# A change to a kernel

A Trainium2 kernel in raw Bass for eight cores. Each change is traced through the code before it is run; then its result is given, and at the end why.

## The inputs

The reference program's inputs, by name, type and shape, before any split over the cores:

~~~text
L0_attn_x: float32 [4, 1024, 256]
L0_attn_g_norm: float32 [256]
L0_attn_Wq: float32 [256, 2048]
L0_attn_Wkv: float32 [256, 256]
L0_attn_Wout: float32 [2048, 256]
L0_attn_g_out: float32 [256]
L0_ffn_w_gate: int8 [256, 1024]
L0_ffn_w_up: int8 [256, 1024]
L0_ffn_w_down: int8 [1024, 256]
L0_ffn_s_gate: float32 [1024]
L0_ffn_s_up: float32 [1024]
L0_ffn_s_down: float32 [256]
~~~

## The kernel

This version passes the check below. Parts that the changes do not touch are left out, as marked.

~~~python
import concourse.bass as bass
from concourse import mybir
from contextlib import ExitStack
CORES = 8
def bass_mqa_postln_swiglu_core(nc, x, g_norm, w_q, w_kv, w_out, g_out,
                                w_gate, w_up, w_down, s_gate, s_up, s_down, out):
    F32, F32R, I8 = mybir.dt.float32, mybir.dt.float32r, mybir.dt.int8
    ALU, ACT, AX = mybir.AluOpType, mybir.ActivationFunctionType, mybir.AxisListType
    w_gate, w_up, w_down = (w.bitcast(I8) for w in (w_gate, w_up, w_down))
    P = 128
    T, D = x.shape
    OWN = out.shape[0]
    DH = w_kv.shape[1] // 2
    H = w_q.shape[1] // DH
    INTER = w_gate.shape[1]
    assert DH == P and D == 2 * P and T == 2 * OWN
    C = D // P
    NT, HT = T // P, OWN // P
    W = 2 * OWN
    UH = NT // 2
    PAIRS = H // 2
    STEPS = 2 * UH
    UNITS = PAIRS * STEPS
    NB = 4
    AHEAD = 2
    KO = INTER // P
    NF = 4
    LAG = 4
    B = 32
    QUADS = P // B
    TURNED = 2 * PAIRS - 5
    LN_EPS, L2_EPS, SCALE = 1e-5, 1e-12, 16.0
    Q_EPS = L2_EPS / (SCALE * SCALE)
    PASSES = ((0, 1), (1, 0), (0, 0))
    SPLIT = 3
    WHOLE = H - SPLIT
    ITEMS = WHOLE + 2 * SPLIT
    LAST = UNITS - SPLIT * UH
    FULL = UNITS - 4
    HQ = OWN // 2
    PT = HT // 2
    HALVES = 2
    AT_Q, AT_DEN_ODD, AT_Y_ODD, AT_Y_EVEN = 0, 1, 2, 6
    AT_SCALE, AT_TURN, AT_MOVED, AT_QT = (1, 2), (1, 2), (4, 6), (4, 7)
# ... lines 45 to 48 left out
    with ExitStack() as top:
        def sem(name):
            return top.enter_context(nc.semaphore(name))
        def sb(name, shape, dt, where=None):
            return (where or top).enter_context(nc.sbuf_tensor(name, shape, dt))
        ps_s = [top.enter_context(nc.psum_tensor(f"ps_s{i}", [P, W], F32)) for i in range(2)]
        ps_aux = top.enter_context(nc.psum_tensor("ps_aux", [P, W], F32))
        ps_out = top.enter_context(nc.psum_tensor("ps_out", [P, W], F32))
        ident = sb("ident", [P, P], F32)
        half_neg = sb("half_neg", [P, NT], F32)
        ln_eps, k_eps, q_eps = (sb(f"{n}_eps", [P, NT], F32) for n in ("ln", "k", "q"))
# ... lines 60 to 67 left out
        k_sumsq = sb("k_sumsq", [P, NT], F32)
        k_sumsq_eps = sb("k_sumsq_eps", [P, NT], F32)
        k_rnorms = sb("k_rnorms", [P, NT], F32)
# ... lines 71 to 88 left out
        den_parts = sb("den_parts", [P, 2, QUADS, HT], F32)
        den_kept = [nc.dram_tensor(f"den_kept{i}", [P, QUADS * HT], F32).ap() for i in range(2)]
# ... lines 91 to 103 left out
            k32 = sb("k32", [P, NT, DH], F32, early)
            k_sq = sb("k_sq", [P, NT, DH], F32, early)
# ... lines 106 to 108 left out
        wd = sb("w_down", [P, KO, D], F32R)
# ... lines 110 to 117 left out
        h32 = [sb(f"h32_{i}", [P, HQ], F32) for i in range(NF)]
# ... lines 119 to 125 left out
        wkv_hi, wkv_lo, wq_hi, wq_lo, wo_hi, wo_lo = map(sem, ("wkv_hi", "wkv_lo", "wq_hi", "wq_lo", "wo_hi", "wo_lo"))
        x_stats, x_mv, x_eps, x_rstd, x_hat = map(sem, ("x_stats", "x_mv", "x_eps", "x_rstd", "x_hat"))
        xt_mm, xt_hi, xt_lo = map(sem, ("xt_mm", "xt_hi", "xt_lo"))
        kv_mm, k_squared, v_hi, v_lo, v_joined, k_sum, k_eps_added, k_rnorm, k_normed = map(
            sem, ("kv_mm", "k_squared", "v_hi", "v_lo", "v_joined", "k_sum", "k_eps_added", "k_rnorm", "k_normed"))
        kt_mm, kt_hi, kt_lo = map(sem, ("kt_mm", "kt_hi", "kt_lo"))
        q_mm, q_squared, q_copied, q_sum, q_eps_added, q_rnorm, q_normed = map(
            sem, ("q_mm", "q_squared", "q_copied", "q_sum", "q_eps_added", "q_rnorm", "q_normed"))
        qt_mm, qt_hi, qt_lo = map(sem, ("qt_mm", "qt_hi", "qt_lo"))
        q_scaled, q_turned = map(sem, ("q_scaled", "q_turned"))
        sum_added, p_turned, den_summed, den_stored, den_moved = map(
            sem, ("sum_added", "p_turned", "den_summed", "den_stored", "den_moved"))
        qt_moved = [sem(f"qt_moved{hd}") for hd in range(2)]
        MOVED = 16 * QUADS
        s_mm, p_done, p_lo_done, pv_mm = map(sem, ("s_mm", "p_done", "p_lo_done", "pv_mm"))
        half_done, half_folded = map(sem, ("half_done", "half_folded"))
        a_done, p_summed = map(sem, ("a_done", "p_summed"))
        den_mm, den_sum, den_inv, ot_hi, ot_lo, y_mm, y_added = map(
            sem, ("den_mm", "den_sum", "den_inv", "ot_hi", "ot_lo", "y_mm", "y_added"))
        post_step, post_mv, post_eps, post_rstd, x2_done = map(
            sem, ("post_step", "post_mv", "post_eps", "post_rstd", "x2_done"))
        f_cast, x2t_mm, x2t_hi, x2t_lo = map(sem, ("f_cast", "x2t_mm", "x2t_hi", "x2t_lo"))
        gu_mm, silu_done, h_done, h_hi, down_mm = map(sem, ("gu_mm", "silu_done", "h_done", "h_hi", "down_mm"))
        y_scaled, y_sum, y_mv, y_eps, y_rstd, y_done, y_stored = map(
            sem, ("y_scaled", "y_sum", "y_mv", "y_eps", "y_rstd", "y_done", "y_stored"))
        h_lo = [sem(f"h_lo{u}") for u in range(HALVES * KO)]
        y_stats = [sem(f"y_stats{t}") for t in range(HT)]
        CONSTS, F_DMAS, F_CASTS = 6, 6, 6
        AT_START, AT_X = 11, (2, 4)
        def item_of(n):
            if n < LAST:
                return n // UH, n % UH
            return WHOLE + (n - LAST) // 2, (n - LAST) % 2
        def columns(e):
            if e < WHOLE:
                return slice(0, OWN)
            g = (e - WHOLE) // SPLIT
            return slice(g * HQ, (g + 1) * HQ)
        def head(e):
            return e if e < WHOLE else WHOLE + (e - WHOLE) % SPLIT
        def tiles(e):
            return range(columns(e).start // P, columns(e).stop // P)
        def bank(e):
            c = columns(e)
            return slice((e % 2) * OWN + c.start, (e % 2) * OWN + c.stop)
        def units_done(e):
            return UH * (e + 1) if e < WHOLE else LAST + 2 * (e - WHOLE + 1)
        def den_ps(e):
            start = 0 if e < WHOLE else OWN
            return ps_aux[:, start:start + P * len(tiles(e))].rearrange("p (t n) -> p t n", n=P)
        def y_ps(e):
            return ps_aux if e < ITEMS - 1 else ps_out
        def half(i):
            return slice(i * HT, (i + 1) * HT)
        def keys(i):
            return slice(i * OWN, (i + 1) * OWN)
        def x_tiles(g):
            return (x_own, x_other)[g // 2][:, (g % 2) * PT:(g % 2 + 1) * PT, :]
        def x_cols(g):
            return slice(g * HQ, (g + 1) * HQ)
        def xt_ps(g):
            return (ps_s[0], ps_aux)[g // 2][:, (g % 2) * OWN:(g % 2 + 1) * OWN].rearrange("p (c t) -> p c t", c=C)
        def q_step(k, hd=1):
            return hd + 1 if k == 0 else k + 2
        def q_sums(of, k, hd):
            return of[:, :] if k else of[:, :].rearrange("p (t h) -> p h t", h=2)[:, hd]
        def adds(e):
            return 2 * min(e, 2 * (PAIRS - 2))
        def by_pe(k):
            return k in (0, PAIRS - 1)
        def pe_turns(k, hd):
            return hd + 1 if k == 0 else 2 + hd + 1
        def dma_turns(k):
            return k if k < PAIRS - 1 else PAIRS - 2
        def q_blocks(hd):
            return q32[:, :].rearrange("p (t h j b) -> p h j t b", h=2, t=HT, b=B)[:, hd]
        def turned(hd):
            return q_turns[:, hd, :].rearrange("p (j t b) -> p j t b", j=QUADS, t=HT)
        def moved(hd):
            return qT32[:, hd, :].rearrange("p (i t b) -> p t i b", i=QUADS, t=HT)
        def by_tile(of):
            return of.rearrange("p (t i b) -> p t i b", t=HT, i=QUADS)
        def q_units(of, k, hd):
            return (of[:, :].rearrange("p (n d) -> p n d", d=DH) if k else
                    of[:, :].rearrange("p (t h d) -> p h t d", h=2, d=DH)[:, hd])
        def down_out(t):
            return (ps_out, ps_aux)[t // PT][:, (t % PT) * OWN:(t % PT) * OWN + D]
        def x2t_ps(g):
            return (ps_s[1], ps_aux)[g][:, OWN:W].rearrange("p (c t) -> p c t", c=C)
        def gate_up_ps(u, m):
            start = (u % 2) * OWN + m * HQ
            return ps_s[(u // 2) % 2][:, start:start + HQ]
        def chunk(u):
            return divmod(u, KO)
        block = top.enter_context(nc.Block())
        @block.sync
        def _(sp):
# ... lines 223 to 240 left out
            def wq_load(k):
                sp.wait_ge(wq_lo, k - 1)
                sp.dma_start(wq_raw[k % 2][:, :, :], wq_v[k]).then_inc(wq_loaded[k % 2], 16)
            def wo_load(k):
                sp.wait_ge(wo_lo, k - 1)
                sp.dma_start(wo_raw[k % 2][:, :, :], wo_v[k]).then_inc(wo_loaded[k % 2], 16)
            def q_move(k, hd):
# ... lines 248 to 250 left out
                for i in range(QUADS):
                    sp.dma_start(qT32[:, hd, i * P:(i + 1) * P],
                                 q_turns[i * B:(i + 1) * B, hd, :].rearrange("a (j n) -> a j n", j=QUADS)).then_inc(qt_moved[hd], 16)
            def den_move(e):
                sp.wait_ge(den_summed, e + 1)
                if e >= 2:
                    sp.wait_ge(den_sum, e - 1)
                sp.dma_start(den_kept[e % 2], den_quads[:, e % 2, :]).then_inc(den_stored, 16)
                sp.wait_ge(den_stored, 16 * (e + 1))
                for i in range(QUADS):
                    sp.dma_start(den_parts[:, e % 2, i, :], den_kept[e % 2][i * B:(i + 1) * B, :].rearrange("a (j t) -> j a t", j=QUADS)).then_inc(den_moved, 16)
            wq_load(2)
            wo_load(2)
            wq_load(3)
            for k in range(PAIRS - 2):
                if k >= 1:
                    den_move(2 * k - 1)
# ... lines 268 to 279 left out
        def _(pool):
            nc.gpsimd.memset(ident[:, :], 0.0).then_inc(const_ready, 1)
            nc.gpsimd.memset(half_neg[:, :], -0.5).then_inc(const_ready, 1)
            for to, eps in ((ln_eps, LN_EPS), (k_eps, L2_EPS), (q_eps, Q_EPS)):
                nc.gpsimd.memset(to[:, :], eps).then_inc(const_ready, 1)
            pool.wait_ge(const_ready, CONSTS - 1)
            nc.gpsimd.affine_select(out=ident[:, :], in_=ident[:, :], compare_op=ALU.not_equal, fill=1.0,
                                    base=0, pattern=[[-1, P]], channel_multiplier=1).then_inc(const_ready, 1)
            def rsqrt(to, eps_to, of, eps, cols, ready, added, done, value):
                n = cols.stop - cols.start
                pool.wait_ge(ready, value)
                nc.gpsimd.tensor_tensor(eps_to[:, cols], of, eps[:, 0:n], ALU.add).then_inc(added, 1)
                pool.wait_ge(added, value)
                nc.gpsimd.tensor_tensor(to[:, cols], eps_to[:, cols], half_neg[:, 0:n], ALU.pow).then_inc(done, 1)
            def x_rstds(g):
                tiles_g = slice(g * PT, (g + 1) * PT)
                rsqrt(rstd, var_eps, mv[:, tiles_g, 1], ln_eps, tiles_g, x_mv, x_eps, x_rstd, g + 1)
            def k_rsqrt(i):
                rsqrt(k_rnorms, k_sumsq_eps, k_sumsq[:, half(i)], k_eps, half(i), k_sum, k_eps_added, k_rnorm, i + 1)
            def q_rsqrt(k, hd=1):
                pool.wait_ge(q_sum, q_step(k, hd))
                n = NT if k else HT
                nc.gpsimd.tensor_tensor(q_sums(sumsq_eps, k, hd), q_sums(sumsq, k, hd), q_eps[:, 0:n], ALU.add).then_inc(q_eps_added, 1)
                pool.wait_ge(q_eps_added, q_step(k, hd))
                nc.gpsimd.tensor_tensor(q_sums(rnorm, k, hd), q_sums(sumsq_eps, k, hd), half_neg[:, 0:n], ALU.pow).then_inc(q_rnorm, 1)
            def wq_split(k):
                pool.wait_ge(wq_hi, k + 1)
                nc.gpsimd.tensor_tensor(wq[k % 2][1][:, :, :], wq_raw[k % 2][:, :, :], wq[k % 2][0][:, :, :], ALU.subtract).then_inc(wq_lo, 1)
            for g in range(2):
                x_rstds(g)
            for g in range(2, NT // PT):
                x_rstds(g)
            q_rsqrt(0, 0)
            q_rsqrt(0, 1)
            k_rsqrt(0)
            pool.wait_ge(q_normed, 2)
            wq_split(1)
            k_rsqrt(1)
            def last_unit(e):
                pool.wait_ge(a_done, adds(e) + 2)
                pool.wait_ge(p_done, UH * (e + 1))
                nc.gpsimd.dma_start(sum_a[:, :], p32[UH - 1][:, :], accum_op=ALU.add).then_inc(sum_added, 16)
            for k in range(PAIRS - 1):
                q_rsqrt(k + 1)
                if k < PAIRS - 2:
                    last_unit(2 * k)
                    last_unit(2 * k + 1)
            def row_rstds(g, i):
                cols = slice(g * PT, (g + 1) * PT)
                rsqrt(rstd, var_eps, mv[:, cols, 1], ln_eps, cols, post_mv, post_eps, post_rstd, 2 * g + i + 1)
            for g in range(HALVES):
                for i in range(2):
                    row_rstds(g, i)
            for t in range(HT):
                rsqrt(rstd, var_eps, mv[:, t:t + 1, 1], ln_eps, slice(t, t + 1), y_mv, y_eps, y_rstd, t + 1)
        @block.scalar
        def _(act):
            def wq_split(k):
                act.wait_ge(wq_loaded[k % 2], 16 * (k // 2 + 1))
                if k >= 2:
                    act.wait_ge(q_mm, k - 1)
                act.activation(wq[k % 2][0][:, :, :], wq_raw[k % 2][:, :, :], ACT.Copy).then_inc(wq_hi, 1)
            def wo_split(k):
                act.wait_ge(wo_loaded[k % 2], 16 * (k // 2 + 1))
                if k >= 2:
                    act.wait_ge(y_mm, 2 * (k - 1))
                act.activation(wo[k % 2][0][:, :, :], wo_raw[k % 2][:, :, :], ACT.Copy).then_inc(wo_hi, 1)
            def cast(i):
                if i < 4:
                    to, of = wg[i // 2][:, i % 2, :], wi8[i // 2][:, i % 2, :]
                else:
                    to, of = (w[:, (i - 4) * (KO // 2):(i - 3) * (KO // 2), :] for w in (wd, wd8))
                act.activation(to, of, ACT.Copy).then_inc(f_cast, 1)
            def x_evac(g):
                act.wait_ge(xt_mm, g + 1)
                for c in range(C):
                    ins = act.activation(xnT[0][:, c, x_cols(g)], xt_ps(g)[:, c, :], ACT.Copy, scale=g_col[:, c:c + 1])
                ins.then_inc(xt_hi, 1)
            def kv_evac(i, ps):
                act.wait_ge(kv_mm, i + 1)
                kv = ps[:, :].rearrange("p (t n) -> p t n", n=2 * DH)
                act.activation(k_sq[:, half(i), :], kv[:, :, 0:DH], ACT.Square).then_inc(k_squared, 1)
                act.activation(v[0][:, half(i), :], kv[:, :, DH:2 * DH], ACT.Copy).then_inc(v_hi, 1)
            def kt_evac(i, ps):
                act.wait_ge(kt_mm, i + 1)
                act.activation(kT[0][:, keys(i)], ps, ACT.Copy).then_inc(kt_hi, 1)
            def q_evac(k, ps):
                act.wait_ge(q_mm, k + 1)
                if k >= 2:
                    act.wait_ge(q_turned, 2 * (k - 1))
                for hd in range(1 if k else 2):
                    act.activation(q_units(q_sq, k, hd), q_units(ps, k, hd), ACT.Square).then_inc(q_squared, 1)
                if by_pe(k):
                    act.activation(q32[:, :].rearrange("p (u a j) -> p u a j", a=B, j=QUADS),
                                   ps[:, :].rearrange("p (u j a) -> p u a j", a=B, j=QUADS), ACT.Copy).then_inc(q_copied, 1)
                else:
                    act.activation(q32[:, :], ps[:, :], ACT.Copy).then_inc(q_copied, 1)
            def q_scale(k, hd):
                act.wait_ge(q_rnorm, q_step(k))
# ... lines 379 to 383 left out
            def qt_moved_evac(k, hd):
                act.wait_ge(qt_moved[hd], MOVED * dma_turns(k))
                act.activation(by_tile(qT[k % 2][0][:, hd, :]), moved(hd), ACT.Copy).then_inc(qt_hi, 1)
            def qt_evac(k, hd, ps):
                act.wait_ge(qt_mm, pe_turns(k, hd))
                act.activation(qT[k % 2][0][:, hd, :], ps, ACT.Copy).then_inc(qt_hi, 1)
            def exps(n):
                act.wait_ge(s_mm, n + 1)
                if n >= NB:
                    act.wait_ge(pv_mm, n + 1 - NB)
                    e, j = item_of(n - NB)
                    if e < 2 * (PAIRS - 2) and j == UH - 1:
                        act.wait_ge(sum_added, 16 * (e + 1))
                    elif e < WHOLE:
                        act.wait_ge(a_done, adds(e) + max(j, 1))
                    else:
                        act.wait_ge(half_done, e - WHOLE + 1)
                if n >= FULL:
                    act.activation(p32[n % NB][:, :], ps_s[n % 2][:, :], ACT.Exp, scale=SCALE).then_inc(p_done, 1)
                    return
                act.activation(p32[n % NB][:, :], ps_s[n % 2][:, :], ACT.Exp, scale=SCALE)
                act.activation(p_hi[n % NB][:, :], ps_s[n % 2][:, :], ACT.Exp, scale=SCALE).then_inc(p_done, 1)
            def out_split(e):
                act.wait_ge(pv_mm, units_done(e))
                if e >= 2:
                    act.wait_ge(y_mm, e - 1)
                act.activation(oT[e % 2][0][:, columns(e)], ps_out[:, bank(e)], ACT.Copy).then_inc(ot_hi, 1)
            act.dma_start(g_col[:, :], g_norm.rearrange("(c p) -> p c", p=P), allow_slow_non_contiguous=True).then_inc(g_loaded, 16)
            wq_split(0)
            act.wait_ge(g_loaded, 16)
            x_evac(0)
            act.wait_ge(wkv_loaded, 16)
            act.activation(wkv[0][:, :, :], wkv_raw[:, :, :], ACT.Copy).then_inc(wkv_hi, 1)
            x_evac(1)
            q_evac(0, ps_s[1])
            x_evac(2)
            kv_evac(0, ps_out)
            qt_evac(0, 0, ps_s[0][:, 0:OWN])
            x_evac(3)
            wq_split(1)
            qt_evac(0, 1, ps_s[1][:, OWN:W])
            kt_evac(0, ps_s[1][:, 0:OWN])
            kv_evac(1, ps_aux)
            exps(0)
            kt_evac(1, ps_out[:, OWN:W])
            exps(1)
            wo_split(0)
            for k in range(PAIRS - 2):
                for s in range(STEPS):
                    n = STEPS * k + s + AHEAD
                    if s == 0 and k >= 1:
                        out_split(2 * k - 1)
                    if s == 0 and k + 2 < PAIRS:
# ... lines 437 to 473 left out
            def x2_evac(g):
                act.wait_ge(x2t_mm, g + 1)
                act.activation(x2T[0][:, :, g * HQ:(g + 1) * HQ], x2t_ps(g), ACT.Copy).then_inc(x2t_hi, 1)
            def hidden_hi(u):
                g, o = chunk(u)
                act.wait_ge(h_done, u + 1)
                act.activation(h[0][:, o, g * HQ:(g + 1) * HQ], h32[u % NF][:, :], ACT.Copy).then_inc(h_hi, 1)
            x2_evac(0)
            out_split(ITEMS - 1)
            for u in range(HALVES * KO):
                if u == KO:
                    x2_evac(1)
                    hidden_hi(u - 1)
                act.wait_ge(gu_mm, u + 1)
                if u >= NF:
                    act.wait_ge(h_done, u - NF + 1)
                act.activation(silu[u % NF][:, :], gate_up_ps(u, 0), ACT.Silu, scale=sg_col[:, u % KO:u % KO + 1]).then_inc(silu_done, 1)
                if u % KO:
                    hidden_hi(u - 1)
            hidden_hi(HALVES * KO - 1)
        @block.vector
        def _(dve):
            def x_norm(g):
                dve.wait_ge(x_loaded[g], 16)
                for t in range(PT):
                    ins = nc.vector.bn_stats(stats[:, g * PT + t, :], x_tiles(g)[:, t, :])
                ins.then_inc(x_stats, 1)
                dve.wait_ge(x_stats, g + 1)
                for t in range(g * PT, (g + 1) * PT):
                    ins = nc.vector.bn_aggr(mv[:, t, :], stats[:, t, :])
                ins.then_inc(x_mv, 1)
# ... lines 505 to 511 left out
            def x_split(g):
                dve.wait_ge(xt_hi, g + 1)
                for c in range(C):
                    ins = nc.vector.scalar_tensor_tensor(out=xnT[1][:, c, x_cols(g)], in0=xt_ps(g)[:, c, :],
                                                         scalar=g_col[:, c:c + 1], in1=xnT[0][:, c, x_cols(g)],
                                                         op0=ALU.mult, op1=ALU.subtract)
                ins.then_inc(xt_lo, 1)
            def k_norm_sum(i):
                dve.wait_ge(k_squared, i + 1)
                nc.vector.tensor_reduce(k_sumsq[:, half(i)], k_sq[:, half(i), :], AX.X, ALU.add).then_inc(k_sum, 1)
            def k_norm(i, ps):
                dve.wait_ge(k_rnorm, i + 1)
                dve.wait_ge(v_hi, i + 1)
                k = ps[:, :].rearrange("p (t s j a) -> p t s a j", s=2, j=QUADS, a=B)[:, :, 0]
                nc.vector.tensor_tensor(k32[:, half(i), :].rearrange("p t (a j) -> p t a j", j=QUADS), k,
                                        k_rnorms[:, half(i)].unsqueeze(2).unsqueeze(3).broadcast_to((P, HT, B, QUADS)), ALU.mult).then_inc(k_normed, 1)
            def v_split(i, ps):
                dve.wait_ge(v_hi, i + 1)
                kv = ps[:, :].rearrange("p (t n) -> p t n", n=2 * DH)
                nc.vector.tensor_tensor(v[1][:, half(i), :], kv[:, :, DH:2 * DH], v[0][:, half(i), :], ALU.subtract).then_inc(v_lo, 1)
            def v_join():
                dve.wait_ge(v_lo, 2)
                nc.vector.tensor_tensor(v32[:, :, :], v[0][:, :, :], v[1][:, :, :], ALU.add).then_inc(v_joined, 1)
            def kt_split(i, ps):
                dve.wait_ge(kt_hi, i + 1)
                nc.vector.tensor_tensor(kT[1][:, keys(i)], ps, kT[0][:, keys(i)], ALU.subtract).then_inc(kt_lo, 1)
            def q_norm_sum(k, hd=1):
                dve.wait_ge(q_squared, q_step(k, hd))
                if k >= 1:
                    dve.wait_ge(q_rnorm, q_step(k - 1))
                nc.vector.tensor_reduce(q_sums(sumsq, k, hd), q_units(q_sq, k, hd), AX.X, ALU.add).then_inc(q_sum, 1)
            def q_turn(k, hd):
                dve.wait_ge(q_scaled, 2 * (k - 1) + hd + 1)
                if k >= 2:
                    dve.wait_ge(qt_moved[hd], MOVED * (k - 1))
                nc.vector.transpose(turned(hd), q_blocks(hd)).then_inc(q_turned, 1)
            def qt_moved_split(k, hd):
                dve.wait_ge(qt_hi, 2 * k + hd + 1)
                nc.vector.tensor_tensor(by_tile(qT[k % 2][1][:, hd, :]), moved(hd), by_tile(qT[k % 2][0][:, hd, :]), ALU.subtract).then_inc(qt_lo, 1)
            def q_norm(k, hd=1):
                dve.wait_ge(q_rnorm, q_step(k, hd))
                dve.wait_ge(q_copied, k + 1)
                n = NT if k else HT
                nc.vector.tensor_tensor(q_units(q32, k, hd), q_units(q32, k, hd),
                                        q_sums(rnorm, k, hd).unsqueeze(2).broadcast_to((P, n, DH)), ALU.mult).then_inc(q_normed, 1)
            def qt_split(k, hd, ps):
                dve.wait_ge(qt_hi, 2 * k + hd + 1)
                nc.vector.tensor_tensor(qT[k % 2][1][:, hd, :], ps, qT[k % 2][0][:, hd, :], ALU.subtract).then_inc(qt_lo, 1)
            def p_split(n):
                dve.wait_ge(p_done, n + 1)
                if n >= NB:
                    dve.wait_ge(pv_mm, n + 1 - NB)
                nc.vector.tensor_tensor(p_lo[n % NB][:, :], p32[n % NB][:, :], p_hi[n % NB][:, :], ALU.subtract).then_inc(p_lo_done, 1)
            def sum_first_units(e):
                if e >= 1:
                    dve.wait_ge(p_summed, e)
                nc.vector.tensor_tensor(sum_a[:, :], p32[0][:, :], p32[1][:, :], ALU.add).then_inc(a_done, 1)
            def sum_unit(e, j):
                dve.wait_ge(a_done, adds(e) + j - 1)
                nc.vector.tensor_tensor(sum_a[:, :], sum_a[:, :], p32[j][:, :], ALU.add).then_inc(a_done, 1)
            def sum_fold(e):
                if e < 2 * (PAIRS - 2):
                    dve.wait_ge(sum_added, 16 * (e + 1))
                else:
                    dve.wait_ge(a_done, adds(e) + 3)
                if e >= TURNED + 2:
                    dve.wait_ge(den_mm, e - 1 - TURNED)
                elif e >= 2:
                    dve.wait_ge(p_turned, e - 1)
                nc.vector.tensor_tensor(p_sum[e % 2][:, :], sum_a[:, 0:OWN], sum_a[:, OWN:W], ALU.add).then_inc(p_summed, 1)
            def wq_split(k):
                dve.wait_ge(wq_hi, k + 1)
                nc.vector.tensor_tensor(wq[k % 2][1][:, :, :], wq_raw[k % 2][:, :, :], wq[k % 2][0][:, :, :], ALU.subtract).then_inc(wq_lo, 1)
            def wo_split(k):
                dve.wait_ge(wo_hi, k + 1)
                nc.vector.tensor_tensor(wo[k % 2][1][:, :, :], wo_raw[k % 2][:, :, :], wo[k % 2][0][:, :, :], ALU.subtract).then_inc(wo_lo, 1)
            def den_turn(e):
                dve.wait_ge(p_summed, e + 1)
                if e >= 1:
                    dve.wait_ge(den_summed, e)
                nc.vector.transpose(fold_b[:, :], p_sum[e % 2][:, :]).then_inc(p_turned, 1)
                dve.wait_ge(p_turned, e + 1)
                nc.vector.tensor_reduce(den_quads[:, e % 2, :].rearrange("p (j t) -> p t j", j=QUADS),
                                        fold_b[:, :].rearrange("p (t j b) -> p t j b", j=QUADS, b=B), AX.X, ALU.add).then_inc(den_summed, 1)
            def den_inverse(e):
                ts = tiles(e)
                if e < TURNED:
                    dve.wait_ge(den_moved, 16 * QUADS * (e + 1))
                    nc.vector.tensor_reduce(den[:, e % 2, :], den_parts[:, e % 2, :, :].rearrange("p i t -> p t i"), AX.X, ALU.add).then_inc(den_sum, 1)
                else:
                    dve.wait_ge(den_mm, e + 1 - TURNED)
                    nc.vector.tensor_reduce(den[:, e % 2, ts.start:ts.stop], den_ps(e), AX.X, ALU.add).then_inc(den_sum, 1)
                dve.wait_ge(den_sum, e + 1)
                nc.vector.reciprocal(rden[:, e % 2, ts.start:ts.stop], den[:, e % 2, ts.start:ts.stop]).then_inc(den_inv, 1)
            def out_split(e):
                dve.wait_ge(ot_hi, e + 1)
                nc.vector.tensor_tensor(oT[e % 2][1][:, columns(e)], ps_out[:, bank(e)], oT[e % 2][0][:, columns(e)], ALU.subtract).then_inc(ot_lo, 1)
            def y_tile(e, t):
# ... lines 610 to 613 left out
                return nc.vector.scalar_tensor_tensor(out=acc_y[:, t, :], in0=ps, scalar=r, in1=acc_y[:, t, :], op0=ALU.mult, op1=ALU.add)
            def y_add(e):
                dve.wait_ge(y_mm, e + 1)
                dve.wait_ge(den_inv, e + 1)
                if e >= 1:
                    dve.wait_ge(y_added, e)
                for t in tiles(e):
                    ins = y_tile(e, t)
                ins.then_inc(y_added, 1)
# ... lines 623 to 640 left out
            x_split(2)
            k_norm_sum(0)
            qt_split(0, 0, ps_s[0][:, 0:OWN])
            q_norm(0, 1)
            k_norm(0, ps_out)
            x_split(3)
            kt_split(0, ps_s[1][:, 0:OWN])
            v_split(0, ps_out)
            qt_split(0, 1, ps_s[1][:, OWN:W])
            k_norm_sum(1)
            k_norm(1, ps_aux)
            v_split(1, ps_aux)
            p_split(0)
            kt_split(1, ps_out[:, OWN:W])
            v_join()
            p_split(1)
            sum_first_units(0)
            wo_split(0)
            for k in range(PAIRS - 2):
                for s in range(STEPS):
                    n = STEPS * k + s + AHEAD
                    if s == 0:
                        if k >= 1:
                            out_split(2 * k - 1)
                        q_norm_sum(k + 1)
                    if s == 2 and k >= 1:
                        den_inverse(2 * k - 1)
                        y_add(2 * k - 1)
                    if s == UH:
                        out_split(2 * k)
                    if s == AT_QT[1]:
                        qt_moved_split(k + 1, 1)
                    if s == AT_Y_EVEN:
                        den_inverse(2 * k)
                        y_add(2 * k)
                    p_split(n)
                    if s in AT_TURN:
                        q_turn(k + 1, AT_TURN.index(s))
                    if s == AT_QT[0]:
                        qt_moved_split(k + 1, 0)
                    if s == 0:
                        if k >= 1:
                            den_turn(2 * k - 1)
                        sum_unit(2 * k, 2)
                    if s == UH - 1:
                        sum_fold(2 * k)
                        den_turn(2 * k)
                        sum_first_units(2 * k + 1)
                    if s == UH:
                        sum_unit(2 * k + 1, 2)
                    if s == STEPS - 1:
                        sum_fold(2 * k + 1)
                    if s == UH + 1:
                        if k + 2 < PAIRS:
# ... lines 695 to 709 left out
            def rows_stats(g, after):
                return rows_step(g, after, lambda t: nc.vector.bn_stats(stats[:, t, :], acc_y[:, t, :]))
# ... lines 712 to 734 left out
            def sum_half(e):
# ... lines 736 to 739 left out
                first = NB * (i % 2) // 2
                nc.vector.tensor_tensor(sum_b[:, :], p32[first][:, :], p32[first + 1][:, :], ALU.add).then_inc(half_done, 1)
            def fold_half(e):
                i = e - WHOLE
                dve.wait_ge(half_done, i + 1)
                dve.wait_ge(p_summed, e)
                nc.vector.tensor_tensor(fold_b[:, :], sum_b[:, 0:OWN], sum_b[:, OWN:W], ALU.add).then_inc(half_folded, 1)
                dve.wait_ge(half_folded, i + 1)
                dve.wait_ge(den_mm, e - 1 - TURNED)
                nc.vector.tensor_tensor(p_sum[e % 2][:, 0:HQ], fold_b[:, 0:HQ], fold_b[:, HQ:OWN], ALU.add).then_inc(p_summed, 1)
            k, n = PAIRS - 2, LAST - UH
            out_split(2 * k - 1)
# ... lines 752 to 809 left out
            def hidden(u):
                dve.wait_ge(silu_done, u + 1)
                if u >= NF:
                    dve.wait_ge(h_lo[u - NF], 1)
                nc.vector.scalar_tensor_tensor(out=h32[u % NF][:, :], in0=gate_up_ps(u, 1), scalar=su_col[:, u % KO:u % KO + 1],
                                               in1=silu[u % NF][:, :], op0=ALU.mult, op1=ALU.mult).then_inc(h_done, 1)
            def hidden_lo(u):
                g, o = chunk(u)
                dve.wait_ge(h_hi, u + 1)
                to = slice(g * HQ, (g + 1) * HQ)
                nc.vector.tensor_tensor(h[1][:, o, to], h32[u % NF][:, :], h[0][:, o, to], ALU.subtract).then_inc(h_lo[u], 1)
            dve.wait_ge(f_loaded, 16 * F_DMAS)
            den_inverse(ITEMS - 1)
# ... lines 823 to 846 left out
            def y_scale(t):
                dve.wait_ge(down_mm, t + 1)
                nc.vector.tensor_tensor(y[:, t, :], down_out(t), sd_b[:, :], ALU.mult).then_inc(y_scaled, 1)
            def y_residual(t):
                dve.wait_ge(y_scaled, t + 1)
                nc.vector.tensor_tensor(y[:, t, :], y[:, t, :], x2[:, t, :], ALU.add).then_inc(y_sum, 1)
            def y_moments(t):
                dve.wait_ge(y_sum, t + 1)
                nc.vector.bn_stats(stats[:, t, :], y[:, t, :]).then_inc(y_stats[t], 1)
                dve.wait_ge(y_stats[t], 1)
                nc.vector.bn_aggr(mv[:, t, :], stats[:, t, :]).then_inc(y_mv, 1)
            def y_norm(t):
                dve.wait_ge(y_rstd, t + 1)
                nc.vector.tensor_scalar(y[:, t, :], y[:, t, :], mv[:, t, 0:1], rstd[:, t:t + 1], ALU.subtract, ALU.mult).then_inc(y_done, 1)
            for u in range(KO, 2 * KO):
                hidden(u)
# ... lines 863 to 867 left out
                if u > KO:
                    hidden_lo(u - 1)
                if u == KO + 2:
                    y_scale(1)
                    y_residual(1)
                if u == KO + 3:
                    y_moments(1)
                if u in (KO + 4, KO + 5):
                    y_norm(u - KO - 4)
            hidden_lo(2 * KO - 1)
            for t in range(PT, HT):
                y_scale(t)
                y_residual(t)
                y_moments(t)
            for t in range(PT, HT):
                y_norm(t)
        @block.tensor
        def _(pe):
# ... lines 886 to 891 left out
            def kv_project(i, ps, ts):
                pe.wait_ge(wkv_lo, 1)
                for t in ts:
                    if t % PT == 0:
                        pe.wait_ge(xt_lo, (i * HT + t) // PT + 1)
                    for c in range(C):
                        for m, (a, w) in enumerate(PASSES):
                            ins = pe.matmul(ps[:, t * 2 * DH:(t + 1) * 2 * DH], xnT[a][:, c, (i * HT + t) * P:(i * HT + t + 1) * P],
                                            wkv[w][:, c, :], start=(c == 0 and m == 0), stop=(c == C - 1 and m == 2))
                if ts.stop == HT:
                    ins.then_inc(kv_mm, 1)
            def k_transpose(i, ps):
                pe.wait_ge(k_normed, i + 1)
                for t in range(HT):
                    ins = pe.transpose(ps[:, t * P:(t + 1) * P], k32[:, i * HT + t, :], ident[:, :])
                ins.then_inc(kt_mm, 1)
            def q_project(k, ps):
                pe.wait_ge(wq_lo, k + 1)
                for t in range(HT):
                    if k == 0 and t % PT == 0:
                        pe.wait_ge(xt_lo, t // PT + 1)
                    for c in range(C):
                        for m, (a, w) in enumerate(PASSES):
                            ins = pe.matmul(ps[:, t * 2 * DH:(t + 1) * 2 * DH], xnT[a][:, c, t * P:(t + 1) * P],
                                            wq[k % 2][w][:, c, :], start=(c == 0 and m == 0), stop=(c == C - 1 and m == 2))
                ins.then_inc(q_mm, 1)
            def q_transpose(k, hd, ps):
                pe.wait_ge(q_normed, hd + 1 if k == 0 else 3)
                for t in range(HT):
                    ins = pe.transpose(ps[:, t * P:(t + 1) * P], q32[:, (2 * t + hd) * DH:(2 * t + hd + 1) * DH], ident[:, :])
                ins.then_inc(qt_mm, 1)
            def scores(n):
                k, hd = divmod(head(item_of(n)[0]), 2)
                if n < LAST and n % UH == 0:
                    pe.wait_ge(qt_lo, n // UH + 1)
                if LAST <= n < LAST + 2 * SPLIT and n % 2 == 0:
                    pe.wait_ge(qt_lo, head(item_of(n)[0]) + 1)
                if n == 0:
                    pe.wait_ge(kt_lo, 1)
                if n == UH // 2:
                    pe.wait_ge(kt_lo, 2)
                if n >= 2:
                    pe.wait_ge(p_done, n - 1)
                q, per = columns(item_of(n)[0]), W // len(tiles(item_of(n)[0])) // P
                j0 = per * item_of(n)[1]
                for j in range(per):
                    for m, (a, w) in enumerate(PASSES):
                        ins = pe.matmul(ps_s[n % 2][:, j * (W // per):(j + 1) * (W // per)], kT[a][:, (j0 + j) * P:(j0 + j + 1) * P],
                                        qT[k % 2][w][:, hd, q], start=(m == 0), stop=(m == 2))
                ins.then_inc(s_mm, 1)
            def second(n):
# ... lines 943 to 950 left out
                if n in (0, UH // 2):
                    pe.wait_ge(v_lo, 1 if n == 0 else 2)
                if i == 0 and e >= 2:
                    pe.wait_ge(ot_lo, e - 1)
# ... lines 955 to 969 left out
            def project(e):
                pe.wait_ge(ot_lo, e + 1)
                k, hd = divmod(head(e), 2)
                pe.wait_ge(wo_lo, k + 1)
                if TURNED <= e < ITEMS - 1:
                    pe.wait_ge(den_inv, e + 1)
                for i, t in enumerate(tiles(e)):
                    for m, (a, w) in enumerate(PASSES):
                        ins = pe.matmul(y_ps(e)[:, i * D:(i + 1) * D], oT[e % 2][a][:, t * P:(t + 1) * P],
                                        wo[k % 2][w][:, hd, :], start=(m == 0), stop=(m == 2))
                ins.then_inc(y_mm, 1)
            def warm_up(count, ps, of):
                for n in range(count):
                    pe.matmul(ps, of[:, 0:P], of[:, 0:OWN], start=True, stop=True)
# ... lines 984 to 1004 left out
            for k in range(PAIRS - 2):
                for s in range(STEPS):
                    n = STEPS * k + s
                    if s == AT_Q:
                        if k >= 1:
                            pe.wait_ge(y_added, 2 * k - 1)
                        else:
                            pe.wait_ge(k_normed, 2)
                            pe.wait_ge(v_lo, 2)
                        q_project(k + 1, ps_aux)
                    scores(n + AHEAD)
                    if s == AT_Y_ODD and k >= 1:
                        pe.wait_ge(q_copied, k + 2)
                        project(2 * k - 1)
# ... lines 1019 to 1030 left out
            def gate_up(u):
                g, o = chunk(u)
                if o == 0:
                    pe.wait_ge(x2t_lo, g + 1)
                if u >= NF:
                    pe.wait_ge(h_done, u - NF + 1)
                for m in range(2):
                    for c in range(C):
                        for a in (1, 0):
                            ins = pe.matmul(gate_up_ps(u, m), wg[m][:, c, o * P:(o + 1) * P], x2T[a][:, c, g * HQ:(g + 1) * HQ],
                                            start=(c == 0 and a == 1), stop=(c == C - 1 and a == 0))
                ins.then_inc(gu_mm, 1)
            def down(u):
                g, o = chunk(u)
                pe.wait_ge(h_lo[u], 1)
                if u == 0:
                    pe.wait_ge(y_added, ITEMS)
                for t in range(g * PT, (g + 1) * PT):
                    for a in (1, 0):
                        ins = pe.matmul(down_out(t), h[a][:, o, t * P:(t + 1) * P], wd[:, o, :],
                                        start=(o == 0 and a == 1), stop=(o == KO - 1 and a == 0))
                    if o == KO - 1:
                        ins.then_inc(down_mm, 1)
            k, n = PAIRS - 2, LAST - UH
            pe.wait_ge(y_added, 2 * k - 1)
            q_project(k + 1, ps_aux)
            scores(n + 2)
            second(n)
# ... lines 1059 to 1113 left out
            for u in range(HALVES * KO):
# ... lines 1115 to 1120 left out
                if u == KO:
                    down(KO - 1)
                if u == 0:
                    denominators(ITEMS - 1)
                    project(ITEMS - 1)
                if u % KO >= LAG:
                    down(u - LAG)
            for u in range(2 * KO - LAG, 2 * KO):
                down(u)
_INS = ['L0_attn_x', 'L0_attn_g_norm', 'L0_attn_Wq', 'L0_attn_Wkv', 'L0_attn_Wout', 'L0_attn_g_out', 'L0_ffn_w_gate',
        'L0_ffn_w_up', 'L0_ffn_w_down', 'L0_ffn_s_gate', 'L0_ffn_s_up', 'L0_ffn_s_down']
def kernel(**inputs):
    import numpy as _np
    import concourse.bacc as _bacc
    from concourse import mybir as _mybir
    from concourse.bass_utils import run_bass_kernel_spmd as _run
    shared = {}
    for name in _INS[1:]:
        a = _np.ascontiguousarray(inputs[name])
        shared[f"in_{name}_dram"] = a.view(_np.int32) if a.dtype == _np.int8 else a
    x = _np.asarray(inputs['L0_attn_x'])
    batches, tokens, width = x.shape
    per = CORES // batches
    own = tokens // per
    in_maps = []
    for core in range(CORES):
        b, i = divmod(core, per)
        rows = _np.roll(x[b], -i * own, axis=0)
        in_maps.append({"in_L0_attn_x_dram": _np.ascontiguousarray(rows), **shared})
    nc = _bacc.Bacc("TRN2", target_bir_lowering=False, num_devices=1, dynamic_dma_scratch_size=1024)
    args = []
    for name in _INS:
        a = in_maps[0][f"in_{name}_dram"]
        args.append(nc.dram_tensor(f"in_{name}_dram", a.shape, _mybir.dt.from_np(a.dtype), kind="ExternalInput").ap())
    args.append(nc.dram_tensor("out_dram", (own, width), _mybir.dt.float32, kind="ExternalOutput").ap())
    bass_mqa_postln_swiglu_core(nc, *args)
    r = _run(nc, in_maps, core_ids=list(range(CORES)))
    out = _np.concatenate([r.results[core]["out_dram"] for core in range(CORES)], axis=0)
    return out.reshape(batches, tokens, width)
~~~

## The check

Each version is built for the chip and then run in the instruction-level simulator with its race detector on. The run must end, and the outputs must be finite and agree with the reference within bounds. A version can fail by a data race, a semaphore race, a deadlock, NaN or inf, wrong values, a read of memory that it has not written, or a refusal by the build. The simulator fills memory that was never written with NaN and refuses most reads of bytes that still belong to an earlier tile.

## Change 1, to the kernel above

~~~diff
--- before.py
+++ after.py
@@ -151,7 +151,7 @@
         h_lo = [sem(f"h_lo{u}") for u in range(HALVES * KO)]
         y_stats = [sem(f"y_stats{t}") for t in range(HT)]
         CONSTS, F_DMAS, F_CASTS = 6, 6, 6
-        AT_START, AT_X = 11, (2, 4)
+        AT_START, AT_X = 11, (2, 0)
         def item_of(n):
             if n < LAST:
                 return n // UH, n % UH
@@ -177,6 +177,10 @@
             return ps_aux if e < ITEMS - 1 else ps_out
         def half(i):
             return slice(i * HT, (i + 1) * HT)
+        def part(j):
+            return slice(0, HT) if j == 0 else slice(HT + (j - 1) * PT, HT + j * PT)
+        def in_half(j):
+            return slice(part(j).start % HT, (part(j).stop - 1) % HT + 1)
         def keys(i):
             return slice(i * OWN, (i + 1) * OWN)
         def x_tiles(g):
@@ -295,7 +299,7 @@
                 tiles_g = slice(g * PT, (g + 1) * PT)
                 rsqrt(rstd, var_eps, mv[:, tiles_g, 1], ln_eps, tiles_g, x_mv, x_eps, x_rstd, g + 1)
             def k_rsqrt(i):
-                rsqrt(k_rnorms, k_sumsq_eps, k_sumsq[:, half(i)], k_eps, half(i), k_sum, k_eps_added, k_rnorm, i + 1)
+                rsqrt(k_rnorms, k_sumsq_eps, k_sumsq[:, part(i)], k_eps, part(i), k_sum, k_eps_added, k_rnorm, i + 1)
             def q_rsqrt(k, hd=1):
                 pool.wait_ge(q_sum, q_step(k, hd))
                 n = NT if k else HT
@@ -315,6 +319,7 @@
             pool.wait_ge(q_normed, 2)
             wq_split(1)
             k_rsqrt(1)
+            k_rsqrt(2)
             def last_unit(e):
                 pool.wait_ge(a_done, adds(e) + 2)
                 pool.wait_ge(p_done, UH * (e + 1))
@@ -355,11 +360,11 @@
                 for c in range(C):
                     ins = act.activation(xnT[0][:, c, x_cols(g)], xt_ps(g)[:, c, :], ACT.Copy, scale=g_col[:, c:c + 1])
                 ins.then_inc(xt_hi, 1)
-            def kv_evac(i, ps):
-                act.wait_ge(kv_mm, i + 1)
-                kv = ps[:, :].rearrange("p (t n) -> p t n", n=2 * DH)
-                act.activation(k_sq[:, half(i), :], kv[:, :, 0:DH], ACT.Square).then_inc(k_squared, 1)
-                act.activation(v[0][:, half(i), :], kv[:, :, DH:2 * DH], ACT.Copy).then_inc(v_hi, 1)
+            def kv_evac(j, ps):
+                act.wait_ge(kv_mm, j + 1)
+                kv = ps[:, :].rearrange("p (t n) -> p t n", n=2 * DH)[:, in_half(j)]
+                act.activation(k_sq[:, part(j), :], kv[:, :, 0:DH], ACT.Square).then_inc(k_squared, 1)
+                act.activation(v[0][:, part(j), :], kv[:, :, DH:2 * DH], ACT.Copy).then_inc(v_hi, 1)
             def kt_evac(i, ps):
                 act.wait_ge(kt_mm, i + 1)
                 act.activation(kT[0][:, keys(i)], ps, ACT.Copy).then_inc(kt_hi, 1)
@@ -421,9 +426,10 @@
             qt_evac(0, 0, ps_s[0][:, 0:OWN])
             x_evac(3)
             wq_split(1)
+            kv_evac(1, ps_aux)
             qt_evac(0, 1, ps_s[1][:, OWN:W])
             kt_evac(0, ps_s[1][:, 0:OWN])
-            kv_evac(1, ps_aux)
+            kv_evac(2, ps_aux)
             exps(0)
             kt_evac(1, ps_out[:, OWN:W])
             exps(1)
@@ -490,7 +496,6 @@
                 act.activation(silu[u % NF][:, :], gate_up_ps(u, 0), ACT.Silu, scale=sg_col[:, u % KO:u % KO + 1]).then_inc(silu_done, 1)
                 if u % KO:
                     hidden_hi(u - 1)
-            hidden_hi(HALVES * KO - 1)
         @block.vector
         def _(dve):
             def x_norm(g):
@@ -518,15 +523,16 @@
                 ins.then_inc(xt_lo, 1)
             def k_norm_sum(i):
                 dve.wait_ge(k_squared, i + 1)
-                nc.vector.tensor_reduce(k_sumsq[:, half(i)], k_sq[:, half(i), :], AX.X, ALU.add).then_inc(k_sum, 1)
+                nc.vector.tensor_reduce(k_sumsq[:, part(i)], k_sq[:, part(i), :], AX.X, ALU.add).then_inc(k_sum, 1)
             def k_norm(i, ps):
                 dve.wait_ge(k_rnorm, i + 1)
                 dve.wait_ge(v_hi, i + 1)
-                k = ps[:, :].rearrange("p (t s j a) -> p t s a j", s=2, j=QUADS, a=B)[:, :, 0]
-                nc.vector.tensor_tensor(k32[:, half(i), :].rearrange("p t (a j) -> p t a j", j=QUADS), k,
-                                        k_rnorms[:, half(i)].unsqueeze(2).unsqueeze(3).broadcast_to((P, HT, B, QUADS)), ALU.mult).then_inc(k_normed, 1)
+                n = part(i).stop - part(i).start
+                k = ps[:, :].rearrange("p (t s j a) -> p t s a j", s=2, j=QUADS, a=B)[:, in_half(i), 0]
+                nc.vector.tensor_tensor(k32[:, part(i), :].rearrange("p t (a j) -> p t a j", j=QUADS), k,
+                                        k_rnorms[:, part(i)].unsqueeze(2).unsqueeze(3).broadcast_to((P, n, B, QUADS)), ALU.mult).then_inc(k_normed, 1)
             def v_split(i, ps):
-                dve.wait_ge(v_hi, i + 1)
+                dve.wait_ge(v_hi, 2 * i + 1)
                 kv = ps[:, :].rearrange("p (t n) -> p t n", n=2 * DH)
                 nc.vector.tensor_tensor(v[1][:, half(i), :], kv[:, :, DH:2 * DH], v[0][:, half(i), :], ALU.subtract).then_inc(v_lo, 1)
             def v_join():
@@ -644,11 +650,13 @@
             q_norm(0, 1)
             k_norm(0, ps_out)
             x_split(3)
+            k_norm_sum(1)
             kt_split(0, ps_s[1][:, 0:OWN])
             v_split(0, ps_out)
             qt_split(0, 1, ps_s[1][:, OWN:W])
-            k_norm_sum(1)
             k_norm(1, ps_aux)
+            k_norm_sum(2)
+            k_norm(2, ps_aux)
             v_split(1, ps_aux)
             p_split(0)
             kt_split(1, ps_out[:, OWN:W])
@@ -663,17 +671,14 @@
                         if k >= 1:
                             out_split(2 * k - 1)
                         q_norm_sum(k + 1)
-                    if s == 2 and k >= 1:
-                        den_inverse(2 * k - 1)
-                        y_add(2 * k - 1)
                     if s == UH:
                         out_split(2 * k)
                     if s == AT_QT[1]:
                         qt_moved_split(k + 1, 1)
+                    p_split(n)
                     if s == AT_Y_EVEN:
                         den_inverse(2 * k)
                         y_add(2 * k)
-                    p_split(n)
                     if s in AT_TURN:
                         q_turn(k + 1, AT_TURN.index(s))
                     if s == AT_QT[0]:
@@ -685,6 +690,9 @@
                     if s == UH - 1:
                         sum_fold(2 * k)
                         den_turn(2 * k)
+                        if k >= 1:
+                            den_inverse(2 * k - 1)
+                            y_add(2 * k - 1)
                         sum_first_units(2 * k + 1)
                     if s == UH:
                         sum_unit(2 * k + 1, 2)
@@ -874,7 +882,6 @@
                     y_moments(1)
                 if u in (KO + 4, KO + 5):
                     y_norm(u - KO - 4)
-            hidden_lo(2 * KO - 1)
             for t in range(PT, HT):
                 y_scale(t)
                 y_residual(t)
@@ -898,10 +905,10 @@
                         for m, (a, w) in enumerate(PASSES):
                             ins = pe.matmul(ps[:, t * 2 * DH:(t + 1) * 2 * DH], xnT[a][:, c, (i * HT + t) * P:(i * HT + t + 1) * P],
                                             wkv[w][:, c, :], start=(c == 0 and m == 0), stop=(c == C - 1 and m == 2))
-                if ts.stop == HT:
+                if i == 1 or ts.stop == HT:
                     ins.then_inc(kv_mm, 1)
             def k_transpose(i, ps):
-                pe.wait_ge(k_normed, i + 1)
+                pe.wait_ge(k_normed, 2 * i + 1)
                 for t in range(HT):
                     ins = pe.transpose(ps[:, t * P:(t + 1) * P], k32[:, i * HT + t, :], ident[:, :])
                 ins.then_inc(kt_mm, 1)
@@ -1009,7 +1016,7 @@
                         if k >= 1:
                             pe.wait_ge(y_added, 2 * k - 1)
                         else:
-                            pe.wait_ge(k_normed, 2)
+                            pe.wait_ge(k_normed, 3)
                             pe.wait_ge(v_lo, 2)
                         q_project(k + 1, ps_aux)
                     scores(n + AHEAD)
@@ -1040,16 +1047,24 @@
                             ins = pe.matmul(gate_up_ps(u, m), wg[m][:, c, o * P:(o + 1) * P], x2T[a][:, c, g * HQ:(g + 1) * HQ],
                                             start=(c == 0 and a == 1), stop=(c == C - 1 and a == 0))
                 ins.then_inc(gu_mm, 1)
-            def down(u):
+            LAST_DOWN = (KO - 1, KO - 2)
+            def down(u, tiles_of=None):
                 g, o = chunk(u)
-                pe.wait_ge(h_lo[u], 1)
+                tiles_of = tiles_of or range(g * PT, (g + 1) * PT)
+                if u < 2 * KO - 1:
+                    pe.wait_ge(h_lo[u], 1)
+                else:
+                    pe.wait_ge(h_done, u + 1)
                 if u == 0:
                     pe.wait_ge(y_added, ITEMS)
-                for t in range(g * PT, (g + 1) * PT):
+                for t in tiles_of:
+                    if u == 2 * KO - 1:
+                        pe.matmul(down_out(t), h32[u % NF][:, (t - g * PT) * P:(t - g * PT + 1) * P], wd[:, o, :].bitcast(F32), start=False, stop=False)
+                        continue
                     for a in (1, 0):
                         ins = pe.matmul(down_out(t), h[a][:, o, t * P:(t + 1) * P], wd[:, o, :],
-                                        start=(o == 0 and a == 1), stop=(o == KO - 1 and a == 0))
-                    if o == KO - 1:
+                                        start=(o == 0 and a == 1), stop=(o == LAST_DOWN[g] and a == 0))
+                    if o == LAST_DOWN[g]:
                         ins.then_inc(down_mm, 1)
             k, n = PAIRS - 2, LAST - UH
             pe.wait_ge(y_added, 2 * k - 1)
@@ -1125,8 +1140,11 @@
                     project(ITEMS - 1)
                 if u % KO >= LAG:
                     down(u - LAG)
-            for u in range(2 * KO - LAG, 2 * KO):
+            for u in range(2 * KO - LAG, 2 * KO - 2):
                 down(u)
+            for t in range(PT, HT):
+                for u in (2 * KO - 1, 2 * KO - 2):
+                    down(u, range(t, t + 1))
 _INS = ['L0_attn_x', 'L0_attn_g_norm', 'L0_attn_Wq', 'L0_attn_Wkv', 'L0_attn_Wout', 'L0_attn_g_out', 'L0_ffn_w_gate',
         'L0_ffn_w_up', 'L0_ffn_w_down', 'L0_ffn_s_gate', 'L0_ffn_s_up', 'L0_ffn_s_down']
 def kernel(**inputs):
~~~

### Trace

1. The hunks in order.
 - `AT_X` becomes `(2, 0)`.
 - New `part(j)` and `in_half(j)` give 0:4, 4:6 and 6:8, for tiles of `k_sumsq`, `k_sq`, `v`, `k32`.
 - `k_rsqrt` uses `part(i)`, and gpsimd gains `k_rsqrt(2)`.
 - `kv_evac` works per part. ACT order is now `kv_evac(1)`, `qt_evac(0, 1)`, `kt_evac(0)`, `kv_evac(2)`.
 - ACT loses `hidden_hi(HALVES * KO - 1)`.
 - `k_norm_sum` and `k_norm` work per part; `v_split` waits `v_hi` at `2 * i + 1`; the DVE prologue is reordered.
 - In the DVE main loop `den_inverse(2 * k - 1)` and `y_add(2 * k - 1)` move from `s == 2` to `s == UH - 1`, behind `den_turn(2 * k)`. The even pair moves behind `p_split(n)`.
 - DVE loses `hidden_lo(2 * KO - 1)`.
 - PE: `kv_mm` rises for each `i == 1` call; `k_normed` thresholds change; `down` takes tiles, uses `h32` and a bitcast `wd` for the last chunk; `down_mm` follows `LAST_DOWN`.

2. Sizes. Four PSUM tensors of `[P, W]` fp32 fit 16 KiB when W is 1024. That gives OWN 512, HT 4, PT 2, UH 4, STEPS 8, two banks per tensor. `part(1)` is 4:6 with `in_half(1)` = 0:2. `part(2)` is 6:8 with `in_half(2)` = slice(2, 7 % 4 + 1) = 2:4. `part(0)` gives 0:4. The shapes in `k_norm` agree: n is 4, 2, 2.

3. Does each part match its bank? `kv_project` writes tile t at columns 256t, so tiles 0, 1 fill bank 0 of `ps_aux` and tiles 2, 3 fill bank 1. `kv_evac(1)` reads bank 0 while PE may write bank 1. `k_norm(1)` waits `v_hi` 2, so ACT has left bank 0; `kv_evac(2)` reads bank 1. `k_norm(2)` and `v_split(1)` wait `v_hi` 3. `x_split(3)` reads bank 1 beside ACT in bank 0. The banks differ at each such overlap.

4. Counts. `kv_mm` must reach 3 for `kv_evac(2)`. The calls of `kv_project` are in a left-out block; the `ts` argument and the test `ts.stop == HT` fit two calls for i = 1, but this is not printed. `k_sum`, `k_eps_added` and `k_rnorm` reach 3 with one producer each. `k_transpose` waits 1 and 3, and `q_project(1)` waits `k_normed` 3. `v_lo` stays at 2. These agree.

5. Can the prologue lock? `k_norm_sum(1)` stands before `kt_split(0)` and waits `k_squared` 2, thus `kv_evac(1)`, whose ACT predecessors are `x_evac(3)` and `wq_split(1)`. The first i = 1 projection needs `xt_lo` 3, from `x_split(2)`, earlier on DVE. `k_norm(1)` needs gpsimd `wq_split(1)`, fed by ACT's `wq_hi` 2, already issued. No printed cycle appears; the PE order is left out. The uses of `AT_X` are left out too.

6. The tail. `down(2KO-1, ...)` waits `h_done` 2KO, raised by the DVE write of `h32[(2KO-1) % NF]`, and nothing later overwrites that slot. Its stationary slice is `(t - 2) * P`, 0:128 or 128:256 of HQ = 256. Both operands are fp32. `start=False` adds onto the open group begun at o = 0. The group then ends with chunk 2KO-2, whose `h_lo` is raised by `hidden_lo(u - 1)` at u = 2KO-1. `down_mm` rises once per tile: tiles 0, 1 at o = KO-1, tiles 2, 3 at KO-2. Tiles 2 and 3 lie in different banks of `ps_aux`, so `y_scale(2)` can read while PE writes tile 3. The removed last `hidden_hi` and `hidden_lo` have no remaining reader. The sum is complete.

7. Even `y_add` behind `p_split(8k + 8)`. That split needs `scores(8k + 8)`, which needs `qt_lo` 2k+3, raised at s = 4 on DVE. PE's printed wait on `y_added` 2k+1 comes at the next `AT_Q`, after those scores. No cycle in the printed lines.

8. Odd `y_add` at s = 3. In front of it stand `p_split(8k + 5)`, `sum_fold(2k)` and `den_turn(2k)`. `exps(8k + 5)` needs `a_done` for item 2k only. PE's `q_project` at s = 0 waits `y_added` 2k-1, met in the previous trip. No lock here.

9. Buffers of the denominators under the new order. `den_turn(2k)` writes `den_quads` slot 0, last used by item 2k-2, whose `den_inverse` ran at s = 6 of the previous trip, behind `den_moved` 64(2k-1). `den_turn(2k-1)` reuses item 2k-3's slot, inverted at s = 3 of the previous trip. `den_parts` slots alternate and `den_move` waits `den_sum` e-1. The slots hold as long as each `den_moved` wait really means its own item.

10. Does it? `den_inverse(e)` has `dve.wait_ge(den_moved, 16 * QUADS * (e + 1))`, a cumulative count over DMAs. Before the change, with k = 1: `den_turn(1)` at s = 0, `den_inverse(1)` waiting 128 at s = 2, `den_turn(2)` at s = 3. The DMAs of item 2 need `sp.wait_ge(den_summed, 3)`, raised by `den_turn(2)`, so they followed the 128 wait. One item's four DMAs were outstanding at a time.

11. After the change, k = 1, s = 3: `den_turn(2)` raises `den_summed` to 3, then `den_inverse(1)` waits 128. What holds back SP's `den_move(2)`? Its waits are `den_summed` 3, now met; `den_sum` 1, raised by `den_inverse(0)` in trip 0; and `den_stored` 48, its own store. None covers the `den_moved` increments of item 1. The `den_stored` wait of `den_move(1)` covers the DRAM write, not the four loads. So item 2's loads may be issued before DVE has passed its wait for 128.

12. Could the queue order them? The Trainium skill's DMA page says completion is not FIFO per issuing engine, and that two DMAs in flight on one semaphore let a later one's increments meet an earlier threshold. Starting from 64, three loads of item 1 plus one of item 2 give 128.

13. Could another chain force item 1's completion before `den_turn(2)`? Its waits are `p_summed` 3, `den_summed` 2 and, for its own transpose, `p_turned` 3. `sum_fold(2)` waits `sum_added` and `p_turned` 1. `project(1)` waits `den_inv` only for `e >= TURNED`. No printed wait goes back to `den_moved`. Part of `q_move` and SP's loop tail are left out; in the printed lines `den_inverse` is the only waiter. The case exists for any k >= 1, which the code's `if k >= 1` branches expect.

14. Weighing. Banks, part counts and the tail close. The denominator move leaves the wait on `den_moved` open to increments of two items. The detector should name that as a semaphore race. The forecast is a semaphore race; the uncertainty is in the left-out SP lines and in the `kv_project` calls.

Verdict before the run: it fails with a semaphore race (chance of passing: 14 in 100).

### Result

The version failed with a semaphore race.

~~~text
SemaphoreRace: SP (I-120) increments semaphore 156:den_moved from 128 to 144 and is not ordered after DVE (I-1270)'s wait for it >= 128, which can be met by SP (I-100) (incremented it to 80), SP (I-101) (incremented it to 96), SP (I-102) (incremented it to 112), SP (I-103) (incremented it to 128) and also by SP (I-101) (incremented it to 96), SP (I-102) (incremented it to 112), SP (I-103) (incremented it to 128) and this update: on hardware the wait may pass after either.
~~~

## Trying a fix

Steps 10 to 12 found it: SP's I-120, 128 to 144, is a load of item 2, and DVE's I-1270 is the wait of `den_inverse(1)`. I-100 to I-103 are item 1's loads. A repair must order item 2's loads after that wait; `den_sum` at `e` does so without another semaphore.

~~~diff
--- before.py
+++ after.py
@@ -258,6 +258,6 @@
             def den_move(e):
                 sp.wait_ge(den_summed, e + 1)
-                if e >= 2:
-                    sp.wait_ge(den_sum, e - 1)
+                if e >= 1:
+                    sp.wait_ge(den_sum, e)
                 sp.dma_start(den_kept[e % 2], den_quads[:, e % 2, :]).then_inc(den_stored, 16)
                 sp.wait_ge(den_stored, 16 * (e + 1))
~~~

`den_sum` reaches e only after `den_inverse(e - 1)` has passed its `den_moved` wait, so no load of item e can be counted there. The stronger count also covers slot reuse. A lock is unlikely: the even turn is followed directly by the odd inverse, and the odd turn by an inverse already run. The remaining risk is a second fault in the left-out `AT_X`, `kv_project` or PE lines, or in the new tail, which the first race hid. Chance of passing: 82 in 100.

The patched version passed the check.

The patched version passed, though not run on a chip, so the race is gone and no other fault shows in this check; no run tested the other hunks alone. The patch cures the fault with more order than needed: for the even items from item 2 on, it holds item e's store as well as its loads behind the reduction in `den_inverse(e - 1)`, and gives up the store's overlap with item e - 1's loads. For the odd items the inverse stands in front of the turn on DVE, in the previous trip, so the odd turn is not followed by it, as the try words it, and nothing new is held. The try is also too strict in saying that a repair must order item 2's loads after the wait: an order after the four completions of item 1, which the wait counts, is enough. A wait of SP for `den_moved` at `16 * QUADS * e`, placed in front of item e's loads, would give that and leave the store free. A semaphore for each slot `e % 2` of `den_parts` would keep that overlap.

## Why change 1 failed

The deciding rule, in the message and in the Trainium skill on DMA, is that two transfers in flight on one semaphore can meet an earlier threshold. Before the change the program order of DVE protected the wait: `den_inverse(2 * k - 1)` stood in front of the `den_turn(2 * k)` that releases the next item's move.

The trace in hindsight. The forecast was right, with the right cause. Step 11 decided it by listing the waits in front of `den_move(2)`, and the count in step 12 is the one that the message allows. One statement is false: step 1 gives 4:6 and 6:8 for `in_half(j)` as well as for `part(j)`, but `in_half` gives 0:2 and 2:4, as step 2 works out; nothing rests on the slip. The result settles the doubt of step 13: no left-out SP line orders item 2's loads behind the wait. The left-out `kv_project` calls of step 4, the PE order and `AT_X` uses of step 5, and the PE order behind step 7 stay unseen. The patched version passed with those lines unchanged, so the check found no fault there. Step 2 inferred W = 1024 from the PSUM size rather than from a printed input shape; neither run tests it directly.

To carry over. When a wait on a cumulative DMA count is moved later past an instruction that releases the next transfer on the same semaphore, list that transfer's own waits and check that they order its increments after the moved wait, or after all the increments that the wait is meant to count. Either order is enough; with neither, the count can be met by the wrong transfer.
